# A change to a kernel

A Trainium2 kernel in Tile for eight cores. Each change is traced through the code before it is run; then its result is given, and at the end why.

## The inputs

From the reference program:

~~~python
kernel_name = 'mk_audio_tower_d1_tok_audfeat1024_r4_880198'
~~~

The reference program's inputs, by name, type and shape, before any split over the cores:

~~~text
x: bfloat16 [8, 750, 256]
L0_tok_conv_w: bfloat16 [256, 256, 2]
L0_tok_conv_b: bfloat16 [256]
L0_tok_ln_gamma: bfloat16 [256]
L0_tok_ln_beta: bfloat16 [256]
L0_attn_W_qkv: bfloat16 [256, 3072]
L0_attn_W_out: bfloat16 [1024, 256]
L0_ffn_router_w: bfloat16 [256, 8]
L0_ffn_router_b: bfloat16 [8]
L0_ffn_w1: bfloat16 [8, 256, 2048]
L0_ffn_b1: bfloat16 [8, 2048]
L0_ffn_w2: bfloat16 [8, 1024, 256]
L0_ffn_b2: bfloat16 [8, 256]
~~~

## The kernel

This version passes the check below.

~~~python
from contextlib import ExitStack
import concourse.bass as bass
from concourse import mybir
from concourse.kernels.custom_comms.mesh import tile_mesh_allgather_device
BF = mybir.dt.bfloat16
F32 = mybir.dt.float32
ALU = mybir.AluOpType
ACT = mybir.ActivationFunctionType
AX = mybir.AxisListType
P = 125
NT = 3
T = 375
NE = 8
CAP = 128
EPS = 1e-5
def input_shard_spec():
    return {"x": (("core_a", "core_b", "hbm"), None, None)}
def kernel(tc, ins, outs):
    nc = tc.nc
    out = outs[0]
    x = ins["x"]
    with (
        tc.sbuf_pool(name="const", bufs=1) as cp,
        tc.sbuf_pool(name="work", bufs=2) as wp,
        tc.psum_pool(name="psb", bufs=2) as pb,
        tc.psum_pool(name="psm", bufs=4) as pm,
    ):
        es = ExitStack()
        ap_ = es.enter_context(tc.sbuf_pool(name="early", bufs=1))
        def mm_tile(shape, dtype=F32):
            return pm.tile(shape, dtype, name="mm", tag="mm")
        x_sb = ap_.tile([P, NT, 512], BF, name="x_sb")
        nc.sync.dma_start(
            out=x_sb[:], in_=x[0, :, :].flatten().rearrange("(c p f) -> p c f", c=NT, p=P)
        )
        cw_sb = ap_.tile([128, 2, 512], BF, name="cw_sb")
        nc.scalar.dma_start(
            out=cw_sb[:],
            in_=ins["L0_tok_conv_w"][:, :, :].flatten().rearrange("(c p f) -> p c f", c=2, p=128),
        )
        rows = cp.tile([1, 784], BF, name="rows")
        nc.scalar.dma_start(out=rows[0:1, 0:256], in_=ins["L0_tok_ln_gamma"][None, :])
        nc.scalar.dma_start(out=rows[0:1, 256:512], in_=ins["L0_tok_ln_beta"][None, :])
        nc.scalar.dma_start(out=rows[0:1, 512:520], in_=ins["L0_ffn_router_b"][None, :])
        nc.scalar.dma_start(out=rows[0:1, 520:776], in_=ins["L0_tok_conv_b"][None, :])
        wqkv = ap_.tile([128, 2, 3072], BF, name="wqkv")
        nc.sync.dma_start(out=wqkv[:], in_=ins["L0_attn_W_qkv"].rearrange("(k p) f -> p k f", p=128))
        wout = cp.tile([128, 8, 256], BF, name="wout")
        nc.sync.dma_start(out=wout[:], in_=ins["L0_attn_W_out"].rearrange("(k p) f -> p k f", p=128))
        rw = cp.tile([128, 2, 8], BF, name="rw")
        nc.sync.dma_start(out=rw[:], in_=ins["L0_ffn_router_w"].rearrange("(k p) f -> p k f", p=128))
        b1s = cp.tile([128, 2048], BF, name="b1s")
        nc.gpsimd.memset(b1s[:], 0.0)
        nc.sync.dma_start(out=b1s[0:8, :], in_=ins["L0_ffn_b1"][:, :])
        b2s = cp.tile([8, 256], BF, name="b2s")
        nc.sync.dma_start(out=b2s[:], in_=ins["L0_ffn_b2"][:, :])
        w1 = cp.tile([128, NE, 2, 2048], BF, name="w1")
        w2 = cp.tile([128, NE, 8, 256], BF, name="w2")
        for e in range(NE):
            nc.sync.dma_start(
                out=w1[:, e, :, :], in_=ins["L0_ffn_w1"][e, :, :].rearrange("(k p) f -> p k f", p=128)
            )
            nc.sync.dma_start(
                out=w2[:, e, :, :], in_=ins["L0_ffn_w2"][e, :, :].rearrange("(k p) f -> p k f", p=128)
            )
        onesf = cp.tile([128, 128], BF, name="onesf")
        nc.vector.memset(onesf[:], 1.0)
        ident = cp.tile([128, 128], BF, name="ident")
        nc.gpsimd.affine_select(
            out=ident[:], in_=onesf[:], pattern=[[-1, 128]], compare_op=ALU.is_equal, fill=0.0, base=0,
            channel_multiplier=1,
        )
        half = cp.tile([128, 128], BF, name="half")
        nc.vector.tensor_scalar(out=half[:], in0=ident[:], scalar1=0.5, scalar2=None, op0=ALU.mult)
        ut = cp.tile([128, 128], BF, name="ut")
        nc.gpsimd.affine_select(
            out=ut[:], in_=onesf[:], pattern=[[1, 128]], compare_op=ALU.is_gt, fill=0.0, base=0,
            channel_multiplier=-1,
        )
        iota = cp.tile([128, NE * CAP], F32, name="iota")
        nc.gpsimd.iota(iota[:], pattern=[[1, NE * CAP]], base=0, channel_multiplier=0,
                       allow_small_or_imprecise_dtypes=True)
        ie = cp.tile([128, NE], F32, name="ie")
        nc.gpsimd.iota(ie[:], pattern=[[1, NE]], base=0, channel_multiplier=0,
                       allow_small_or_imprecise_dtypes=True)
        iem8 = cp.tile([128, NE], F32, name="iem8")
        nc.vector.tensor_scalar(out=iem8[:], in0=ie[:], scalar1=-8.0, scalar2=None, op0=ALU.add)
        sel = cp.tile([128, NE, CAP], BF, name="sel")
        nc.vector.memset(sel[:], 1.0)
        nc.gpsimd.affine_select(
            out=sel[:], in_=sel[:], pattern=[[-1, NE], [0, CAP]], compare_op=ALU.is_equal, fill=0.0,
            base=0, channel_multiplier=1,
        )
        neghalf = cp.tile([128, NT], F32, name="neghalf")
        nc.vector.memset(neghalf[:], -0.5)
        gb = cp.tile([128, 520], F32, name="gb")
        g_ps = mm_tile([128, 512])
        nc.tensor.matmul(g_ps[:], lhsT=onesf[0:1, :], rhs=rows[0:1, 0:512], start=True, stop=True)
        nc.scalar.copy(gb[:, 0:512], g_ps[:])
        g_ps2 = mm_tile([128, 8])
        nc.tensor.matmul(g_ps2[:], lhsT=onesf[0:1, :], rhs=rows[0:1, 512:520], start=True, stop=True)
        nc.scalar.copy(gb[:, 512:520], g_ps2[:])
        cwt = ap_.tile([128, 2, 2, 256], BF, name="cwt")
        cwv = cw_sb[:].rearrange("p c (i k) -> p c k i", k=2)
        for k in range(2):
            tp = mm_tile([128, 2, 256], BF)
            for ih in range(2):
                for oc in range(2):
                    nc.tensor.transpose(
                        tp[:, ih, oc * 128:(oc + 1) * 128], cwv[:, oc, k, ih * 128:(ih + 1) * 128], ident[:]
                    )
            nc.scalar.copy(cwt[:, k, :, :], tp[:])
        xt = ap_.tile([128, NT, 4, P], BF, name="xt")
        for c in range(NT):
            tp = mm_tile([128, 4, 128], BF)
            for q in range(4):
                nc.tensor.transpose(tp[:, q, 0:P], x_sb[:, c, q * 128:(q + 1) * 128], ident[0:P, 0:P])
            nc.vector.tensor_copy(xt[:, c, :, :], tp[:, :, 0:P])
        def layernorm_stats(src, c):
            st = wp.tile([P, nc.vector.BN_STATS_DIM], F32, name="st")
            nc.vector.bn_stats(out=st[:], in_=src)
            mv = wp.tile([P, nc.vector.BN_AGGR_DIM], F32, name="mv")
            nc.vector.bn_aggr(out=mv[:], in_=st[:])
            ve = wp.tile([P, 1], F32, name="ve")
            nc.vector.tensor_scalar(out=ve[:], in0=mv[:, 1:2], scalar1=EPS, scalar2=None, op0=ALU.add)
            rstd = wp.tile([P, 1], F32, name="rstd")
            nc.gpsimd.tensor_tensor(out=rstd[:], in0=ve[:], in1=neghalf[0:P, 0:1], op=ALU.pow)
            return mv, rstd
        h = cp.tile([P, NT, 256], F32, name="h")
        n1 = ap_.tile([P, NT, 256], BF, name="n1")
        nT = ap_.tile([128, 2, T], BF, name="nT")
        for c in range(NT):
            ps = mm_tile([P, 256])
            nc.tensor.matmul(ps[:], lhsT=onesf[0:1, 0:P], rhs=rows[0:1, 520:776], start=True, stop=False)
            for k in range(2):
                for ih in range(2):
                    q = k * 2 + ih
                    nc.tensor.matmul(ps[:, ih * 128:(ih + 1) * 128], lhsT=xt[:, c, q, :], rhs=half[:],
                                     start=False, stop=False, skip_group_check=True)
                    nc.tensor.matmul(ps[:], lhsT=xt[:, c, q, :], rhs=cwt[:, k, ih, :], start=False, stop=(q == 3),
                                     skip_group_check=(q != 3))
            mv, rstd = layernorm_stats(ps[:], c)
            t1 = wp.tile([P, 256], F32, name="t1")
            nc.vector.tensor_scalar(out=t1[:], in0=ps[:], scalar1=mv[:, 0:1], scalar2=rstd[:],
                                    op0=ALU.subtract, op1=ALU.mult)
            nc.vector.tensor_tensor(out=t1[:], in0=t1[:], in1=gb[0:P, 0:256], op=ALU.mult)
            nc.vector.tensor_tensor(out=h[:, c, :], in0=t1[:], in1=gb[0:P, 256:512], op=ALU.add)
            mv2, rstd2 = layernorm_stats(h[:, c, :], c)
            nc.vector.tensor_scalar(out=n1[:, c, :], in0=h[:, c, :], scalar1=mv2[:, 0:1], scalar2=rstd2[:],
                                    op0=ALU.subtract, op1=ALU.mult)
            tp = mm_tile([128, 2, 128], BF)
            for k in range(2):
                nc.tensor.transpose(tp[:, k, 0:P], n1[:, c, k * 128:(k + 1) * 128], ident[0:P, 0:P])
            nc.scalar.copy(nT[:, :, c * P:(c + 1) * P], tp[:, :, 0:P])
        vaug = ap_.tile([P, NT, 16, 65], BF, name="vaug")
        nc.vector.memset(vaug[:, :, :, 64:65], 1.0)
        qk = ap_.tile([128, 2, 8, T], BF, name="qk")
        def qk_proj(hp):
            for s in range(2):
                ps = mm_tile([128, T])
                for k in range(2):
                    col = s * 1024 + hp * 128
                    nc.tensor.matmul(ps[:], lhsT=wqkv[:, k, col:col + 128], rhs=nT[:, k, :], start=(k == 0),
                                     stop=(k == 1))
                nc.vector.tensor_copy(qk[:, s, hp, :], ps[:])
        def v_proj(c, half_):
            ps = mm_tile([P, 512])
            for k in range(2):
                col = 2048 + half_ * 512
                nc.tensor.matmul(ps[:], lhsT=nT[:, k, c * P:(c + 1) * P], rhs=wqkv[:, k, col:col + 512],
                                 start=(k == 0), stop=(k == 1))
            nc.vector.tensor_copy(vaug[:, c, half_ * 8:(half_ + 1) * 8, 0:64],
                                  ps[:].rearrange("p (h d) -> p h d", d=64))
        O = ap_.tile([P, NT, 1024], BF, name="O")
        OT = ap_.tile([128, 8, T], BF, name="OT")
        OFF = [0, 375, 625]
        def attn_pair(hp):
            pts = []
            for hh in range(2):
                b = hh * 64
                sc = pb.tile([P, 2, 512], F32, name="sc", tag="big")
                for j in range(3):
                    lo, n = j * P, T - j * P
                    dst = sc[:, 0, 0:375] if j == 0 else (sc[:, 1, 0:250] if j == 1 else sc[:, 1, 250:375])
                    nc.tensor.matmul(dst, lhsT=qk[b:b + 64, 1, hp, lo:lo + P], rhs=qk[b:b + 64, 0, hp, lo:T],
                                     start=True, stop=True)
                pt = wp.tile([P, 750], BF, name="pt", bufs=4)
                nc.scalar.activation(out=pt[:].rearrange("p (b f) -> p b f", b=2), in_=sc[:, :, 0:375],
                                     func=ACT.Exp, scale=0.125)
                for j in range(3):
                    blk = pt[:, OFF[j]:OFF[j] + P]
                    nc.gpsimd.affine_select(out=blk, in_=blk, pattern=[[1, P]], compare_op=ALU.is_ge, fill=0.0,
                                            base=0, channel_multiplier=-1)
                pts.append(pt)
            av = mm_tile([P, 2, 3, 65])
            for hh in range(2):
                pt = pts[hh]
                for i in range(3):
                    for j in range(i + 1):
                        o = OFF[j] + (i - j) * P
                        nc.tensor.matmul(av[:, hh, i, :], lhsT=pt[:, o:o + P], rhs=vaug[:, j, hp * 2 + hh, :],
                                         start=(j == 0), stop=(j == i))
            r = wp.tile([P, 2, 3, 1], F32, name="r")
            nc.vector.reciprocal(r[:], av[:, :, :, 64:65])
            nc.vector.tensor_tensor(
                out=O[:, :, hp * 128:(hp + 1) * 128].rearrange("p i (h d) -> p h i d", h=2),
                in0=av[:, :, :, 0:64], in1=r[:].to_broadcast([P, 2, 3, 64]), op=ALU.mult,
            )
            tp = mm_tile([128, 3, 128], BF)
            for i in range(3):
                nc.tensor.transpose(tp[:, i, 0:P], O[:, i, hp * 128:(hp + 1) * 128], ident[0:P, 0:P])
            nc.vector.tensor_copy(OT[:, hp, :].rearrange("p (i t) -> p i t", i=3), tp[:, :, 0:P])
        for c in range(NT):
            v_proj(c, 0)
        qk_proj(0)
        for c in range(NT):
            v_proj(c, 1)
        for hp in range(8):
            if hp < 7:
                qk_proj(hp + 1)
            attn_pair(hp)
        h2 = cp.tile([P, NT, 256], F32, name="h2")
        n2 = cp.tile([P, NT, 256], BF, name="n2")
        n2T = cp.tile([128, 2, T], BF, name="n2T")
        lg = cp.tile([P, NT, NE], F32, name="lg")
        for c in range(NT):
            ps = mm_tile([P, 256])
            for hp in range(8):
                nc.tensor.matmul(ps[:], lhsT=OT[:, hp, c * P:(c + 1) * P], rhs=wout[:, hp, :], start=(hp == 0),
                                 stop=(hp == 7))
            nc.vector.tensor_tensor(out=h2[:, c, :], in0=ps[:], in1=h[:, c, :], op=ALU.add)
            mv, rstd = layernorm_stats(h2[:, c, :], c)
            nc.vector.tensor_scalar(out=n2[:, c, :], in0=h2[:, c, :], scalar1=mv[:, 0:1], scalar2=rstd[:],
                                    op0=ALU.subtract, op1=ALU.mult)
            tp = mm_tile([128, 2, 128], BF)
            for k in range(2):
                nc.tensor.transpose(tp[:, k, 0:P], n2[:, c, k * 128:(k + 1) * 128], ident[0:P, 0:P])
            nc.scalar.copy(n2T[:, :, c * P:(c + 1) * P], tp[:, :, 0:P])
            lp = mm_tile([P, NE])
            for k in range(2):
                nc.tensor.matmul(lp[:], lhsT=n2T[:, k, c * P:(c + 1) * P], rhs=rw[:, k, :], start=(k == 0),
                                 stop=(k == 1))
            nc.vector.tensor_tensor(out=lg[:, c, :], in0=lp[:], in1=gb[0:P, 512:520], op=ALU.add)
        es.close()
        lp_ = tc.sbuf_pool(name="late", bufs=1, reuse_waits="tile")
        lp_ = es.enter_context(lp_)
        mx = cp.tile([P, NT, 1], F32, name="mx")
        nc.vector.tensor_reduce(out=mx[:], in_=lg[:], axis=AX.X, op=ALU.max)
        ge = cp.tile([P, NT, NE], F32, name="ge")
        nc.vector.tensor_tensor(out=ge[:], in0=lg[:], in1=mx[:].to_broadcast([P, NT, NE]), op=ALU.is_ge)
        nc.vector.tensor_tensor(out=ge[:], in0=ge[:], in1=iem8[0:P, None, :].to_broadcast([P, NT, NE]), op=ALU.mult)
        idx = cp.tile([P, NT, 1], F32, name="idx")
        nc.vector.tensor_reduce(out=idx[:], in_=ge[:], axis=AX.X, op=ALU.min)
        oh = cp.tile([P, NT, NE], BF, name="oh")
        nc.vector.tensor_tensor(out=oh[:], in0=iem8[0:P, None, :].to_broadcast([P, NT, NE]),
                                in1=idx[:].to_broadcast([P, NT, NE]), op=ALU.is_equal)
        cum = mm_tile([P, NT, NE])
        for c in range(NT):
            for c2 in range(c + 1):
                nc.tensor.matmul(cum[:, c, :], lhsT=(ut if c2 == c else onesf)[0:P, 0:P], rhs=oh[:, c2, :],
                                 start=(c2 == 0), stop=(c2 == c))
        rk = cp.tile([P, NT, NE], F32, name="rk")
        nc.vector.tensor_tensor(out=rk[:], in0=cum[:], in1=oh[:], op=ALU.mult)
        rank = cp.tile([P, NT, 1], F32, name="rank")
        nc.vector.tensor_reduce(out=rank[:], in_=rk[:], axis=AX.X, op=ALU.add)
        slot = cp.tile([P, NT, 1], F32, name="slot")
        nc.vector.tensor_scalar(out=idx[:], in0=idx[:], scalar1=8.0, scalar2=float(CAP), op0=ALU.add, op1=ALU.mult)
        nc.vector.tensor_tensor(out=slot[:], in0=idx[:], in1=rank[:], op=ALU.add)
        perm = lp_.tile([P, NT, NE * CAP], BF, name="perm")
        for c in range(NT):
            nc.vector.tensor_scalar(out=perm[:, c, :], in0=iota[0:P, :], scalar1=slot[:, c, :], scalar2=None,
                                    op0=ALU.is_equal)
        xg = lp_.tile([128, 2, NE * CAP], BF, name="xg")
        for hf in range(2):
            for k in range(2):
                ps = mm_tile([128, 512])
                for c in range(NT):
                    nc.tensor.matmul(ps[:], lhsT=n2[:, c, k * 128:(k + 1) * 128],
                                     rhs=perm[:, c, hf * 512:(hf + 1) * 512], start=(c == 0), stop=(c == NT - 1))
                nc.scalar.copy(xg[:, k, hf * 512:(hf + 1) * 512], ps[:])
        permT = lp_.tile([128, NE, T], BF, name="permT")
        for c in range(NT):
            tp = mm_tile([128, NE, 128], BF)
            for e in range(NE):
                nc.tensor.transpose(tp[:, e, 0:P], perm[:, c, e * CAP:(e + 1) * CAP], ident[0:P, 0:P])
            nc.vector.tensor_copy(permT[:, :, c * P:(c + 1) * P], tp[:, :, 0:P])
        ohT = lp_.tile([8, NT, P], BF, name="ohT")
        tp = mm_tile([8, NT, 128], BF)
        for c in range(NT):
            nc.tensor.transpose(tp[:, c, 0:P], oh[:, c, :], ident[0:P, 0:P])
        nc.vector.tensor_copy(ohT[:], tp[:, :, 0:P])
        Y = lp_.tile([128, NE, 256], BF, name="Y")
        for e in range(NE):
            z = wp.tile([128, 8, CAP], BF, name="z")
            rhs = [xg[:, k, e * CAP:(e + 1) * CAP] for k in range(2)]
            for hf in range(2):
                hps = pb.tile([128, 2, 4, CAP], F32, name="hps", tag="big")
                for ag in range(2):
                    for m in range(4):
                        col = ag * 1024 + (hf * 4 + m) * 128
                        dst = hps[:, ag, m, :]
                        for k in range(2):
                            nc.tensor.matmul(dst, lhsT=w1[:, e, k, col:col + 128], rhs=rhs[k], start=(k == 0),
                                             stop=False)
                        nc.tensor.matmul(dst, lhsT=b1s[:, col:col + 128], rhs=sel[:, e, :], start=False, stop=True)
                th = wp.tile([128, 4, CAP], F32, name="th")
                nc.scalar.activation(out=th[:], in_=hps[:, 1, :, :], func=ACT.Tanh, scale=0.5)
                nc.vector.scalar_tensor_tensor(out=z[:, hf * 4:(hf + 1) * 4, :], in0=th[:], scalar=1.0,
                                               in1=hps[:, 0, :, :], op0=ALU.add, op1=ALU.mult)
            yps = mm_tile([128, 2, CAP])
            for dh in range(2):
                for m in range(8):
                    nc.tensor.matmul(yps[:, dh, :], lhsT=w2[:, e, m, dh * 128:(dh + 1) * 128], rhs=z[:, m, :],
                                     start=(m == 0), stop=(m == 7))
            yT = wp.tile([128, 2, CAP], BF, name="yT")
            nc.scalar.mul(yT[:], yps[:], 0.5)
            tp = mm_tile([128, 256], BF)
            for dh in range(2):
                nc.tensor.transpose(tp[:, dh * 128:(dh + 1) * 128], yT[:, dh, :], ident[:])
            nc.vector.tensor_copy(Y[:, e, :], tp[:])
        fin = lp_.tile([P, NT, 256], BF, name="fin")
        for c in range(NT):
            ps = mm_tile([P, 256])
            for e in range(NE):
                nc.tensor.matmul(ps[:], lhsT=permT[:, e, c * P:(c + 1) * P], rhs=Y[:, e, :], start=(e == 0),
                                 stop=False)
            nc.tensor.matmul(ps[:], lhsT=ohT[:, c, :], rhs=b2s[:], start=False, stop=True)
            nc.vector.tensor_tensor(out=fin[:, c, :], in0=ps[:], in1=h2[:, c, :], op=ALU.add)
        every = lp_.tile([P, 8, NT * 256], BF, name="every")
        tile_mesh_allgather_device(tc, every[:], fin[:].rearrange("p c d -> p (c d)"), "R p f -> S p R f",
                                   replica_groups=[list(range(8))])
        for r in range(8):
            nc.sync.dma_start(out=out[r, :, :].rearrange("(c p) d -> p c d", p=P),
                              in_=every[:, r, :].rearrange("p (c d) -> p c d", c=NT))
        es.close()
~~~

## The check

Each version is built for the chip and then run in the instruction-level simulator with its race detector on. The run must end, and the outputs must be finite and agree with the reference within bounds. A version can fail by a data race, a semaphore race, a deadlock, NaN or inf, wrong values, a read of memory that it has not written, or a refusal by the build. The simulator fills memory that was never written with NaN and refuses most reads of bytes that still belong to an earlier tile. Tile gives a tile its slot at its first write; tiles of one tag take their slots in the order in which the code first writes them, while other ready work may be reordered; a deadlock over slots is found when the kernel is built.

## Change 1, to the kernel above

~~~diff
--- before.py
+++ after.py
@@ -1,11 +1,14 @@
 from contextlib import ExitStack
 import concourse.bass as bass
 from concourse import mybir
-from concourse.kernels.custom_comms.mesh import tile_mesh_allgather_device
+from concourse.libnrt import PhysicalAddress, get_dma_mask_from_physical, logical_to_physical_core_id
 BF = mybir.dt.bfloat16
 F32 = mybir.dt.float32
+F16 = mybir.dt.float16
+I32 = mybir.dt.int32
 ALU = mybir.AluOpType
 ACT = mybir.ActivationFunctionType
+EngineType = mybir.EngineType
 AX = mybir.AxisListType
 P = 125
 NT = 3
@@ -29,22 +32,25 @@
         ap_ = es.enter_context(tc.sbuf_pool(name="early", bufs=1))
         def mm_tile(shape, dtype=F32):
             return pm.tile(shape, dtype, name="mm", tag="mm")
+        xv = x[0, :, :].flatten().rearrange("(c p f) -> p c f", c=NT, p=P)
         x_sb = ap_.tile([P, NT, 512], BF, name="x_sb")
-        nc.sync.dma_start(
-            out=x_sb[:], in_=x[0, :, :].flatten().rearrange("(c p f) -> p c f", c=NT, p=P)
-        )
+        nc.sync.dma_start(out=x_sb[:, 0, :], in_=xv[:, 0, :])
         cw_sb = ap_.tile([128, 2, 512], BF, name="cw_sb")
         nc.scalar.dma_start(
             out=cw_sb[:],
             in_=ins["L0_tok_conv_w"][:, :, :].flatten().rearrange("(c p f) -> p c f", c=2, p=128),
         )
+        for c in range(1, NT):
+            nc.sync.dma_start(out=x_sb[:, c, :], in_=xv[:, c, :])
         rows = cp.tile([1, 784], BF, name="rows")
+        nc.scalar.dma_start(out=rows[0:1, 520:776], in_=ins["L0_tok_conv_b"][None, :])
         nc.scalar.dma_start(out=rows[0:1, 0:256], in_=ins["L0_tok_ln_gamma"][None, :])
         nc.scalar.dma_start(out=rows[0:1, 256:512], in_=ins["L0_tok_ln_beta"][None, :])
+        wqkv = ap_.tile([128, 2, 3072], BF, name="wqkv")
+        wqv = ins["L0_attn_W_qkv"].rearrange("(k p) f -> p k f", p=128)
+        for s3 in (2, 0, 1):
+            nc.sync.dma_start(out=wqkv[:, :, s3 * 1024:(s3 + 1) * 1024], in_=wqv[:, :, s3 * 1024:(s3 + 1) * 1024])
         nc.scalar.dma_start(out=rows[0:1, 512:520], in_=ins["L0_ffn_router_b"][None, :])
-        nc.scalar.dma_start(out=rows[0:1, 520:776], in_=ins["L0_tok_conv_b"][None, :])
-        wqkv = ap_.tile([128, 2, 3072], BF, name="wqkv")
-        nc.sync.dma_start(out=wqkv[:], in_=ins["L0_attn_W_qkv"].rearrange("(k p) f -> p k f", p=128))
         wout = cp.tile([128, 8, 256], BF, name="wout")
         nc.sync.dma_start(out=wout[:], in_=ins["L0_attn_W_out"].rearrange("(k p) f -> p k f", p=128))
         rw = cp.tile([128, 2, 8], BF, name="rw")
@@ -77,7 +83,7 @@
             out=ut[:], in_=onesf[:], pattern=[[1, 128]], compare_op=ALU.is_gt, fill=0.0, base=0,
             channel_multiplier=-1,
         )
-        iota = cp.tile([128, NE * CAP], F32, name="iota")
+        iota = cp.tile([128, NE * CAP], F16, name="iota")
         nc.gpsimd.iota(iota[:], pattern=[[1, NE * CAP]], base=0, channel_multiplier=0,
                        allow_small_or_imprecise_dtypes=True)
         ie = cp.tile([128, NE], F32, name="ie")
@@ -162,43 +168,41 @@
                     col = s * 1024 + hp * 128
                     nc.tensor.matmul(ps[:], lhsT=wqkv[:, k, col:col + 128], rhs=nT[:, k, :], start=(k == 0),
                                      stop=(k == 1))
-                nc.vector.tensor_copy(qk[:, s, hp, :], ps[:])
+                (nc.scalar.copy if s == 0 else nc.vector.tensor_copy)(qk[:, s, hp, :], ps[:])
         def v_proj(c, half_):
             ps = mm_tile([P, 512])
             for k in range(2):
                 col = 2048 + half_ * 512
                 nc.tensor.matmul(ps[:], lhsT=nT[:, k, c * P:(c + 1) * P], rhs=wqkv[:, k, col:col + 512],
                                  start=(k == 0), stop=(k == 1))
-            nc.vector.tensor_copy(vaug[:, c, half_ * 8:(half_ + 1) * 8, 0:64],
-                                  ps[:].rearrange("p (h d) -> p h d", d=64))
+            (nc.scalar.copy if half_ == 0 else nc.vector.tensor_copy)(
+                vaug[:, c, half_ * 8:(half_ + 1) * 8, 0:64], ps[:].rearrange("p (h d) -> p h d", d=64))
         O = ap_.tile([P, NT, 1024], BF, name="O")
         OT = ap_.tile([128, 8, T], BF, name="OT")
         OFF = [0, 375, 625]
         def attn_pair(hp):
-            pts = []
-            for hh in range(2):
-                b = hh * 64
-                sc = pb.tile([P, 2, 512], F32, name="sc", tag="big")
-                for j in range(3):
-                    lo, n = j * P, T - j * P
+            pt = wp.tile([P, 2, 750], BF, name="pt", bufs=3)
+            scs = [pb.tile([P, 2, 512], F32, name="sc", tag="big") for _ in range(2)]
+            for j in range(3):
+                for hh in range(2):
+                    b, sc = hh * 64, scs[hh]
+                    lo = j * P
                     dst = sc[:, 0, 0:375] if j == 0 else (sc[:, 1, 0:250] if j == 1 else sc[:, 1, 250:375])
                     nc.tensor.matmul(dst, lhsT=qk[b:b + 64, 1, hp, lo:lo + P], rhs=qk[b:b + 64, 0, hp, lo:T],
                                      start=True, stop=True)
-                pt = wp.tile([P, 750], BF, name="pt", bufs=4)
-                nc.scalar.activation(out=pt[:].rearrange("p (b f) -> p b f", b=2), in_=sc[:, :, 0:375],
+            for hh in range(2):
+                nc.scalar.activation(out=pt[:, hh, :].rearrange("p (b f) -> p b f", b=2), in_=scs[hh][:, :, 0:375],
                                      func=ACT.Exp, scale=0.125)
-                for j in range(3):
-                    blk = pt[:, OFF[j]:OFF[j] + P]
-                    nc.gpsimd.affine_select(out=blk, in_=blk, pattern=[[1, P]], compare_op=ALU.is_ge, fill=0.0,
-                                            base=0, channel_multiplier=-1)
-                pts.append(pt)
+            for j in range(3):
+                blk = pt[:, :, OFF[j]:OFF[j] + P]
+                nc.gpsimd.affine_select(out=blk, in_=blk, pattern=[[0, 2], [1, P]], compare_op=ALU.is_ge, fill=0.0,
+                                        base=0, channel_multiplier=-1)
             av = mm_tile([P, 2, 3, 65])
             for hh in range(2):
-                pt = pts[hh]
                 for i in range(3):
                     for j in range(i + 1):
                         o = OFF[j] + (i - j) * P
-                        nc.tensor.matmul(av[:, hh, i, :], lhsT=pt[:, o:o + P], rhs=vaug[:, j, hp * 2 + hh, :],
+                        nc.tensor.matmul(av[:, hh, i, :], lhsT=pt[:, hh, o:o + P], rhs=vaug[:, j, hp * 2 + hh, :],
                                          start=(j == 0), stop=(j == i))
             r = wp.tile([P, 2, 3, 1], F32, name="r")
             nc.vector.reciprocal(r[:], av[:, :, :, 64:65])
@@ -266,6 +270,38 @@
         slot = cp.tile([P, NT, 1], F32, name="slot")
         nc.vector.tensor_scalar(out=idx[:], in0=idx[:], scalar1=8.0, scalar2=float(CAP), op0=ALU.add, op1=ALU.mult)
         nc.vector.tensor_tensor(out=slot[:], in0=idx[:], in1=rank[:], op=ALU.add)
+        cnt = mm_tile([1, NE])
+        for c in range(NT):
+            nc.tensor.matmul(cnt[:], lhsT=onesf[0:P, 0:1], rhs=oh[:, c, :], start=(c == 0), stop=(c == NT - 1))
+        cnt_i = lp_.tile([1, NE], I32, name="cnt_i")
+        nc.vector.tensor_scalar(out=cnt_i[:], in0=cnt[:], scalar1=1.0, scalar2=float(CAP), op0=ALU.max, op1=ALU.min)
+        regs = [nc.tensor.alloc_register(name=f"cnt{e}") for e in range(NE)]
+        one_r = nc.tensor.alloc_register(name="one")
+        nc.tensor.reg_mov(one_r, 1)
+        sreg = [nc.tensor.shape_register(e) for e in range(NE)]
+        sregs = {}
+        for eng, pats in ((nc.scalar, (4, 2)),):
+            rr = [eng.alloc_register(name=f"{eng.engine.name}cnt{e}") for e in range(NE)]
+            one = eng.alloc_register(name=f"{eng.engine.name}one")
+            eng.reg_mov(one, 1)
+            four = {}
+            for v in (2, 4, CAP):
+                four[v] = eng.alloc_register(name=f"{eng.engine.name}v{v}")
+                eng.reg_mov(four[v], v)
+            for g in range(2):
+                eng.load(rr[g * 4:(g + 1) * 4], cnt_i[0:1, g * 4:(g + 1) * 4])
+                for ip, pn in enumerate(pats):
+                    hs = [eng.shape_register(ip * 8 + e) for e in range(g * 4, g * 4 + 4)]
+                    eng.move_shape(hs, [[(one, r), (four[CAP], four[pn]), (one, one), (one, one)]
+                                        for r in rr[g * 4:(g + 1) * 4]])
+                    for e, hreg in zip(range(g * 4, g * 4 + 4), hs):
+                        sregs[eng.engine.name, pn, e] = hreg
+        for g in range(2):
+            nc.tensor.load(regs[g * 4:(g + 1) * 4], cnt_i[0:1, g * 4:(g + 1) * 4])
+            nc.tensor.move_shape(
+                sreg[g * 4:(g + 1) * 4],
+                [[(one_r, r), (one_r, one_r), (one_r, one_r), (one_r, one_r)] for r in regs[g * 4:(g + 1) * 4]],
+            )
         perm = lp_.tile([P, NT, NE * CAP], BF, name="perm")
         for c in range(NT):
             nc.vector.tensor_scalar(out=perm[:, c, :], in0=iota[0:P, :], scalar1=slot[:, c, :], scalar2=None,
@@ -289,35 +325,49 @@
         for c in range(NT):
             nc.tensor.transpose(tp[:, c, 0:P], oh[:, c, :], ident[0:P, 0:P])
         nc.vector.tensor_copy(ohT[:], tp[:, :, 0:P])
+        hpss = [pb.tile([128, 2, 4, CAP], F32, name="hps", tag="big") for i in range(2)]
+        for t_ in hpss:
+            nc.scalar.memzero(t_[:, 0, :, :])
+        ths = [lp_.tile([128, 4, CAP], F32, name=f"th{i}") for i in range(2)]
+        for t_ in ths:
+            nc.gpsimd.memset(t_[:], 0.0)
+        yTs = [lp_.tile([128, 2, CAP], BF, name=f"yT{i}") for i in range(2)]
+        for t_ in yTs:
+            nc.gpsimd.memset(t_[:], 0.0)
         Y = lp_.tile([128, NE, 256], BF, name="Y")
         for e in range(NE):
             z = wp.tile([128, 8, CAP], BF, name="z")
-            rhs = [xg[:, k, e * CAP:(e + 1) * CAP] for k in range(2)]
+            dyn = lambda ap: ap.shape_from_register(sreg[e])
+            rhs = [dyn(xg[:, k, e * CAP:(e + 1) * CAP]) for k in range(2)]
             for hf in range(2):
-                hps = pb.tile([128, 2, 4, CAP], F32, name="hps", tag="big")
+                hps, th = hpss[hf], ths[hf]
                 for ag in range(2):
                     for m in range(4):
                         col = ag * 1024 + (hf * 4 + m) * 128
-                        dst = hps[:, ag, m, :]
+                        dst = dyn(hps[:, ag, m, :])
                         for k in range(2):
                             nc.tensor.matmul(dst, lhsT=w1[:, e, k, col:col + 128], rhs=rhs[k], start=(k == 0),
                                              stop=False)
-                        nc.tensor.matmul(dst, lhsT=b1s[:, col:col + 128], rhs=sel[:, e, :], start=False, stop=True)
-                th = wp.tile([128, 4, CAP], F32, name="th")
-                nc.scalar.activation(out=th[:], in_=hps[:, 1, :, :], func=ACT.Tanh, scale=0.5)
+                        nc.tensor.matmul(dst, lhsT=b1s[:, col:col + 128], rhs=dyn(sel[:, e, :]), start=False, stop=True)
+                ash = sregs["Activation", 4, e]
+                nc.scalar.activation(out=th[:].shape_from_register(ash),
+                                     in_=hps[:, 1, :, :].shape_from_register(ash), func=ACT.Tanh, scale=0.5)
                 nc.vector.scalar_tensor_tensor(out=z[:, hf * 4:(hf + 1) * 4, :], in0=th[:], scalar=1.0,
                                                in1=hps[:, 0, :, :], op0=ALU.add, op1=ALU.mult)
             yps = mm_tile([128, 2, CAP])
             for dh in range(2):
                 for m in range(8):
-                    nc.tensor.matmul(yps[:, dh, :], lhsT=w2[:, e, m, dh * 128:(dh + 1) * 128], rhs=z[:, m, :],
+                    nc.tensor.matmul(dyn(yps[:, dh, :]), lhsT=w2[:, e, m, dh * 128:(dh + 1) * 128], rhs=dyn(z[:, m, :]),
                                      start=(m == 0), stop=(m == 7))
-            yT = wp.tile([128, 2, CAP], BF, name="yT")
-            nc.scalar.mul(yT[:], yps[:], 0.5)
+            yT = yTs[e % 2]
+            ysh = sregs["Activation", 2, e]
+            nc.scalar.activation(out=yT[:].shape_from_register(ysh), in_=yps[:].shape_from_register(ysh),
+                                 func=ACT.Copy, scale=0.5)
             tp = mm_tile([128, 256], BF)
             for dh in range(2):
                 nc.tensor.transpose(tp[:, dh * 128:(dh + 1) * 128], yT[:, dh, :], ident[:])
             nc.vector.tensor_copy(Y[:, e, :], tp[:])
+        every = lp_.tile([P, NT, 8, 256], BF, name="every")
         fin = lp_.tile([P, NT, 256], BF, name="fin")
         for c in range(NT):
             ps = mm_tile([P, 256])
@@ -326,10 +376,28 @@
                                  stop=False)
             nc.tensor.matmul(ps[:], lhsT=ohT[:, c, :], rhs=b2s[:], start=False, stop=True)
             nc.vector.tensor_tensor(out=fin[:, c, :], in0=ps[:], in1=h2[:, c, :], op=ALU.add)
-        every = lp_.tile([P, 8, NT * 256], BF, name="every")
-        tile_mesh_allgather_device(tc, every[:], fin[:].rearrange("p c d -> p (c d)"), "R p f -> S p R f",
-                                   replica_groups=[list(range(8))])
-        for r in range(8):
-            nc.sync.dma_start(out=out[r, :, :].rearrange("(c p) d -> p c d", p=P),
-                              in_=every[:, r, :].rearrange("p (c d) -> p c d", c=NT))
+        nc.vector.tensor_copy(every[:, :, 0, :], fin[:])
+        ov = out.rearrange("r (c p) d -> p c r d", p=P)
+        with tc.collective(replica_groups=[list(range(8))], shared_outs=[every[:]], sems=NT) as cc:
+            for arm in tc.SwitchCoreId([EngineType.Pool, EngineType.SP], n=128):
+                me = arm.pa.phys
+                base = arm.logical - arm.logical % 8
+                rank = arm.logical % 8
+                if rank:
+                    dst = logical_to_physical_core_id(base)
+                    pa = PhysicalAddress.from_phys(dst, node_id=arm.node_id_4)
+                    for c in range(NT):
+                        cc.remote_dma(
+                            every[:, c, rank, :], fin[:, c, :], remote_sem=cc.sems[c], pid=pa.pnc,
+                            routing_id=pa.rid, dma_engine_mask=get_dma_mask_from_physical(me, dst),
+                        )
+                else:
+                    cc.wait_entry_barrier(synchronizes=[every[:]])
+                    for c in range(NT):
+                        inc = 0
+                        for r in range(1, 8):
+                            m = get_dma_mask_from_physical(logical_to_physical_core_id(base + r), me)
+                            inc += bin(m).count("1")
+                        cc.wait_inc(cc.sems[c], inc, acquire=[every[:, c, :, :]])
+                        nc.sync.dma_start(out=ov[:, c, :, :], in_=every[:, c, :, :])
         es.close()
~~~

### Trace

1. Hunks in diff order.
 - Imports: drops `tile_mesh_allgather_device`, adds core-id helpers, F16, I32, EngineType.
 - Loads: `x_sb` arrives in three DMAs, `wqkv` in three column blocks, and the `rows` order changes.
 - `iota`: F32 becomes F16.
 - Copies: the `qk` query half and `vaug` half 0 move to ScalarE.
 - `attn_pair`: two `sc` tiles (tag `big`) live at once, one `pt` [P,2,750] with 3 bufs, and one mask per j for both heads.
 - Counts: `cnt` (tag `mm`), `cnt_i`, registers and shape registers on TensorE and ScalarE.
 - Expert loop: `hpss`, `ths`, `yTs` become persistent, and operands take register shapes.
 - Tail: `every` becomes [P,NT,8,256]; a hand-written gather goes to rank 0 with `sems=NT`.

2. Do the split loads still cover every byte? `x_sb` is loaded for c=0, then 1 and 2. The `wqkv` loop `(2, 0, 1)` gives columns 2048:3072, 0:1024, 1024:2048 for both k. `rows` gets 520:776, 0:256, 256:512 and 512:520, while 776:784 is never read. Each name is the one later matmuls use, so coverage closes.

3. Is F16 exact for `iota`? The largest value is 8*128-1 = 1023. F16 has 11 significant bits, so integers up to 2048 are exact. `slot` stays F32, and the Trainium skill says VectorE computes in FP32 internally. The comparison is unchanged.

4. ScalarE copies from PSUM. `(nc.scalar.copy if s == 0 ...)` reads an F32 PSUM tile and writes BF to SBUF, a path ScalarE has. The `vaug` column 64 is still written by the memset. Legal.

5. Attention, hp=0. `scs` makes two tiles of 4096 bytes per partition, two banks each, so `big` with bufs=2 takes four banks and `mm` four more: eight in all. First writes are j=0 hh=0, then j=0 hh=1, in list order. Could adjacent matmuls from row tiles 0 and 64 collide in one bank? They write different `sc` tiles, hence different banks. Within one tile, j=1 writes bank 1 columns 0:250 and j=2 columns 250:375, both from the same row half with each group a single matmul, so a second start clears only bits and loses no data.

6. Slots at hp=1: `sc` needs the Exp of hp=0 to finish. That Exp needs a `pt` slot, one of three, and `pt` is freed by the `av` matmuls of an earlier hp, which precede it. There is no cycle. At hp=7 the picture is the same.

7. Mask: `blk = pt[:, :, OFF[j]:OFF[j] + P]` with `pattern=[[0, 2], [1, P]]` gives f - p for both heads, keeping f >= p. Blocks start at 0, 375 and 625. Exp writes 2*375 columns per head, all 750. The reader `pt[:, hh, o:o + P]` at hh=1, i=2, j=2 uses 625:750, inside the row. `OFF` matches.

8. Space. Const is about 125,500 bytes, early about 55,900, and work about 15,500 including 9,000 for `pt`: near 197,000 of roughly 212,992. Late sums to about 40,100 and follows early. Fits, with margin above 5 KiB.

9. Counts. `cnt` sums three one-hot chunks on one output partition, start at c=0, stop at c=2. It is clamped to [1,128] and written as int32 to SBUF, with integers exact. Registers load four at a time: g=0 experts 0..3, g=1 experts 4..7. TensorE shape registers are 0..7; ScalarE uses `ip*8+e`, 0..15, with no overlap. How many registers the builder grants is not printed.

10. Shapes. TensorE uses (1, r), so `hps[:, ag, m, :]`, `xg` slices, `sel[:, e, :]`, `yps[:, dh, :]` and `z[:, m, :]` all run r columns at step 1. ScalarE uses (1, r), (128, 4) for `th` and `hps[:, 1]`, and (128, 2) for `yT` and `yps`. The steps of all four tiles are CAP = 128. These agree, provided the first pair is the innermost dimension, as the layout of the list implies.

11. Does a full-width read meet unwritten columns? At e=0, hf=0, say r=47: `hps[:, 1]` is written and read on 47 columns per m. VectorE reads all of `th[:]` and `hps[:, 0, :, :]`; the first was memset to 0, the second had `nc.scalar.memzero(t_[:, 0, :, :])`, which covers 4*128 floats, one full bank. So z is 0 past column 47. `yps` is written and read on 47 columns per dh. `yT` was memset before its full transpose, and `Y` is full.

12. Later trips: at e=1, `hps[:, 0]` past r holds e=0 values, which are finite. At e=2, `yTs[0]` keeps e=0 columns. Those become extra rows of `Y[:, 2, :]`. `permT` has a one only at a real slot whose rank is below r, so the extra rows are multiplied by zero. At e=7 the same holds. An expert with no token runs one column of zeros in `xg` and adds nothing.

13. PSUM bits: in one bank the groups m=0..3 run one after another, each k=0 start, k=1, bias stop. A later start clears bits of finished groups, not data. Same for `yps` dh=0 then 1. The `memzero` sits before the first matmul on the same tile, so Tile orders it, and no accumulation is seeded by it.

14. Slots for `hpss`: both `big` slots go to these tiles after the last two `sc` tiles, and no other `big` tile follows. The `mm` tiles are all short-lived. No slot cycle.

15. Gather. Each sender (rank 1..7) sends `fin[:, c, :]` to `every[:, c, rank, :]`, on `cc.sems[c]`, c=0..2. Rank 0 waits per c for the summed mask bits from seven sources, computed with the same (source, destination) arguments as the sender uses. Separate semaphores per c prevent chunk 1 from meeting chunk 0's wait. `acquire=[every[:, c, :, :]]` names the bytes the next DMA reads. Whether each mask bit is one increment is not printed; both ends use the same function.

16. Could a remote write land in `every` before its bytes are free at rank 0? `every` has its local first write, `tensor_copy(every[:, :, 0, :], fin[:])`, before the collective, and `shared_outs=[every[:]]` plus `wait_entry_barrier` names it. Senders print no barrier wait of their own; how `remote_dma` waits for the ready signal is in unseen lines. Slot r=0 is local and 1..7 remote, so they are disjoint.

17. Output: rank 0's `ov[:, c, :, :]` is [p, r, d], matching `every[:, c, :, :]`, and three DMAs cover every out row. Do the other seven cores write `out`? They do not: the `if rank:` arm contains only sends. The earlier version had every core write all rows. If the check reads each core's own copy, seven would be unwritten. Which copy it compares is not printed, so this stays the open risk.

18. Weighing: the dynamic shapes, the stale columns, the slots and the gather indices close on printed lines. The riskiest new access in computation is the full read of `hps[:, 0, :, :]`, closed by `nc.scalar.memzero`. What remains is outputs on ranks 1..7 and the collective's hidden handshake. The forecast is a pass; the likeliest failure would be unwritten output.

Verdict before the run: it passes the check (chance of passing: 70 in 100).

### Result

The version passed the check.

## Why change 1 passed

A near version read memory that it had not written, or went out of bounds:

~~~text
concourse.bass_interp.WorkerFailure: Worker process crashed during simulation: 1 (exit code 1), 2 (exit code 1), 3 (exit code 1), 4 (exit code 1), 5 (exit code 1), 6 (exit code 1), 7 (exit code 1), 8 (exit code 1)
Worker 1 raised RuntimeError: Attempt to read data for psum tensor hps_877 (id: 87) accessed memory that's potentially conflicting with
- sc_656 (line 185, id: 64)
(The other workers' errors are in this exception's `raised`, and on stderr.)
~~~

From that version to this one (the hunks that bear on the fault; one other is left out):

~~~diff
--- before.py
+++ after.py
@@ -280,4 +280,21 @@
         nc.tensor.reg_mov(one_r, 1)
         sreg = [nc.tensor.shape_register(e) for e in range(NE)]
+        sregs = {}
+        for eng, pats in ((nc.scalar, (4, 2)),):
+            rr = [eng.alloc_register(name=f"{eng.engine.name}cnt{e}") for e in range(NE)]
+            one = eng.alloc_register(name=f"{eng.engine.name}one")
+            eng.reg_mov(one, 1)
+            four = {}
+            for v in (2, 4, CAP):
+                four[v] = eng.alloc_register(name=f"{eng.engine.name}v{v}")
+                eng.reg_mov(four[v], v)
+            for g in range(2):
+                eng.load(rr[g * 4:(g + 1) * 4], cnt_i[0:1, g * 4:(g + 1) * 4])
+                for ip, pn in enumerate(pats):
+                    hs = [eng.shape_register(ip * 8 + e) for e in range(g * 4, g * 4 + 4)]
+                    eng.move_shape(hs, [[(one, r), (four[CAP], four[pn]), (one, one), (one, one)]
+                                        for r in rr[g * 4:(g + 1) * 4]])
+                    for e, hreg in zip(range(g * 4, g * 4 + 4), hs):
+                        sregs[eng.engine.name, pn, e] = hreg
         for g in range(2):
             nc.tensor.load(regs[g * 4:(g + 1) * 4], cnt_i[0:1, g * 4:(g + 1) * 4])
@@ -309,4 +326,13 @@
             nc.tensor.transpose(tp[:, c, 0:P], oh[:, c, :], ident[0:P, 0:P])
         nc.vector.tensor_copy(ohT[:], tp[:, :, 0:P])
+        hpss = [pb.tile([128, 2, 4, CAP], F32, name="hps", tag="big") for i in range(2)]
+        for t_ in hpss:
+            nc.scalar.memzero(t_[:, 0, :, :])
+        ths = [lp_.tile([128, 4, CAP], F32, name=f"th{i}") for i in range(2)]
+        for t_ in ths:
+            nc.gpsimd.memset(t_[:], 0.0)
+        yTs = [lp_.tile([128, 2, CAP], BF, name=f"yT{i}") for i in range(2)]
+        for t_ in yTs:
+            nc.gpsimd.memset(t_[:], 0.0)
         Y = lp_.tile([128, NE, 256], BF, name="Y")
         for e in range(NE):
@@ -315,5 +341,5 @@
             rhs = [dyn(xg[:, k, e * CAP:(e + 1) * CAP]) for k in range(2)]
             for hf in range(2):
-                hps = pb.tile([128, 2, 4, CAP], F32, name="hps", tag="big")
+                hps, th = hpss[hf], ths[hf]
                 for ag in range(2):
                     for m in range(4):
@@ -324,6 +350,7 @@
                                              stop=False)
                         nc.tensor.matmul(dst, lhsT=b1s[:, col:col + 128], rhs=dyn(sel[:, e, :]), start=False, stop=True)
-                th = wp.tile([128, 4, CAP], F32, name="th")
-                nc.scalar.activation(out=th[:], in_=hps[:, 1, :, :], func=ACT.Tanh, scale=0.5)
+                ash = sregs["Activation", 4, e]
+                nc.scalar.activation(out=th[:].shape_from_register(ash),
+                                     in_=hps[:, 1, :, :].shape_from_register(ash), func=ACT.Tanh, scale=0.5)
                 nc.vector.scalar_tensor_tensor(out=z[:, hf * 4:(hf + 1) * 4, :], in0=th[:], scalar=1.0,
                                                in1=hps[:, 0, :, :], op0=ALU.add, op1=ALU.mult)
~~~

The riskiest place is where a full-width read meets a tile that the matmuls fill only in part. `dst = dyn(hps[:, ag, m, :])` writes only as many columns as expert e has tokens, clamped to between 1 and 128. VectorE still reads `in1=hps[:, 0, :, :]` in full.

The deciding rule is the check's: most reads of bytes that still belong to an earlier tile are refused. In the near version a new `hps` of tag `big` is made for each `hf`, and two reads of it were full: Tanh over `hps[:, 1, :, :]` and VectorE over `hps[:, 0, :, :]`. The unwritten columns still belonged to `sc`, which shares the tag, and the message says so: `hps_877` conflicts with `sc_656`. It does not say which read; Tanh, first in the code, is likely.

Both are closed here. `nc.scalar.memzero(t_[:, 0, :, :])` writes 4*128 fp32, the whole 2 KiB half, on two tiles kept for all experts. `hps[:, 1, :, :].shape_from_register(ash)` narrows Tanh to the counted columns, with `ash` from `sregs`. The rest of `th` was set by `nc.gpsimd.memset(t_[:], 0.0)`, so VectorE reads only written bytes.

On a chip the near version's stale columns would likely be harmless, since `yps` takes `dyn(z[:, m, :])`; not run.

The trace in hindsight. The forecast was right. Step 11 decided it: with r=47 it found the full reads of `th[:]` and `hps[:, 0, :, :]` and closed them by the memset and `memzero`; step 14 shows that `hps` follows `sc` in tag `big`. The space sums of step 8 recount to about 125,450, 55,880, 15,300 and 40,060 bytes.

Step 10 rested on an assumed dimension order for `move_shape`, step 15 on unprinted mask counts, step 16 on the unseen handshake. The pass shows that, in this simulator run, these raised no fault. It also settles the doubt of step 17: output written by rank 0 alone is accepted by this check.

To carry over. When a matmul's output is cut to a register-held count, list every later reader of that PSUM tile; each must be cut to the same count or have the remaining columns written first.
